# A change to a kernel

A Trainium2 kernel in raw Bass. Each change is traced through the code before it is run; then its result is given, and at the end why.

## The inputs

From the reference program:

~~~python
kernel_name = 'mk_sandwich_d2_jaxref_r4_0d4db4'
~~~

The reference program's inputs, by name, type and shape:

~~~text
L0_attn_x: float32 [2, 2048, 256]
L0_attn_rms1_w: float32 [256]
L0_attn_rms2_w: float32 [256]
L0_attn_W_in: float32 [1024, 256]
L0_attn_conv_w: float32 [512, 1, 4]
L0_attn_conv_b: float32 [512]
L0_attn_W_xproj: float32 [96, 512]
L0_attn_W_dt: float32 [512, 64]
L0_attn_b_dt: float32 [512]
L0_attn_A_log: float32 [512, 16]
L0_attn_D_skip: float32 [512]
L0_attn_W_out: float32 [256, 512]
L0_attn_W_router: float32 [8, 256]
L0_attn_gate_w: float32 [8, 512, 256]
L0_attn_up_w: float32 [8, 512, 256]
L0_attn_down_w: float32 [8, 256, 512]
L0_ffn_W_r: float32 [256, 256]
L0_ffn_W_k: float32 [256, 256]
L0_ffn_W_v: float32 [256, 256]
L0_ffn_mu_r: float32 [256]
L0_ffn_mu_k: float32 [256]
L1_attn_w_qkv: float32 [768, 256]
L1_attn_b_qkv: float32 [768]
L1_attn_w_o: float32 [256, 256]
L1_attn_b_o: float32 [256]
L1_ffn_ln1_weight: float32 [256]
L1_ffn_ln1_bias: float32 [256]
L1_ffn_ln2_weight: float32 [256]
L1_ffn_ln2_bias: float32 [256]
L1_ffn_qkv_weight: float32 [384, 256]
L1_ffn_proj_weight: float32 [256, 256]
L1_ffn_router_weight: float32 [8, 256]
L1_ffn_moe_w1: float32 [8, 256, 512]
L1_ffn_moe_w2: float32 [8, 512, 256]
~~~

## The kernel

This version passes the check below. Parts that the changes do not touch are left out, as marked.

~~~python
import concourse.bass as bass
from concourse import mybir
from contextlib import ExitStack
fp32 = mybir.dt.float32
bf16 = mybir.dt.bfloat16
i32 = mybir.dt.int32
u32 = mybir.dt.uint32
ALU = mybir.AluOpType
ACT = mybir.ActivationFunctionType
AX = mybir.AxisListType
P = 128
D = 256
DC = D // P
B, L = 2, 2048
TILES = B * L // P
BT = L // P
ED = 512
EC = ED // P
NS = 16
# ... lines 20 to 22 left out
TJ = T // P
NB = L // T
# ... lines 25 to 32 left out
def lin(unit, per, off):
    a, b, i = unit
    return per * b + off if i is None else i * (per * a) + (per * b + off)
class Link:
    def __init__(self, eng, sem, base=0, pad=None):
        self.eng, self.sem, self.n, self.base, self.pad = eng, sem, 0, base, pad
# ... lines 39 to 50 left out
    def sb(self, name, shape, dt=fp32):
        return self.ctx.enter_context(self.nc.sbuf_tensor(f"{self.tag}_{name}", shape, dt))
    def ps(self, name, shape, dt=fp32):
        return self.ctx.enter_context(self.nc.psum_tensor(f"{self.tag}_{name}", shape, dt))
    def sem(self, name):
        s = self.nc.alloc_semaphore(name=f"{self.tag}_{name}")
        self.sems.append(s)
        return s
# ... lines 59 to 73 left out
        self.MV2 = m.sb("mean_var2", [P, TILES, 2])
        self.RS = m.sb("rstd", [P, TILES])
        self.RS2 = m.sb("rstd2", [P, TILES])
        self.zero2 = m.sb("zero2", [P, DC])
        self.ln2_w = m.sb("ln2_w", [P, DC])
        self.ln2_b = m.sb("ln2_b", [P, DC])
        self.top = m.sb("top", [P, TILES, 2])
        self.token = m.sb("token", [P, NP], u32)
        self.pair = m.sb("pair", [P, NP], u32)
        self.plan = m.sb("plan", [1, NP], i32)
def init_phase(nc, per):
    with ExitStack() as ctx:
        s = Mem(nc, ctx, "i", per.sems).sem("ident")
        block = ctx.enter_context(nc.Block())
        @block.gpsimd
        def _(pool):
            pool.memset(per.ident[:], 0.0).then_inc(s, 1)
            pool.wait_ge(s, 1)
            pool.affine_select(out=per.ident[:], in_=per.ident[:], compare_op=ALU.not_equal, fill=1.0,
                               base=0, pattern=[[-1, P]], channel_multiplier=1).then_inc(s, 1)
            pool.memset(per.MU[:], 0.0).then_inc(s, 1)
            pool.memset(per.zero2[:], 0.0).then_inc(s, 1)
            pool.wait_ge(s, 4)
def mamba_phase(nc, io, per):
    H, LG, R2, ident = per.H, per.LG, per.R2, per.ident
    NBUF = 4
    with ExitStack() as ctx:
        m = Mem(nc, ctx, "a", per.sems)
        w_z = m.sb("w_z", [P, DC, ED])
        w_x = m.sb("w_x", [P, KC, DC, ED])
        w_proj = m.sb("w_proj", [P, EC, R + 2 * NS])
        w_dt = m.sb("w_dt", [R, ED])
        w_out = m.sb("w_out", [P, EC, D])
        w_router = m.sb("w_router", [P, DC, E])
        rms1 = m.sb("rms1", [P, DC])
        conv_b = m.sb("conv_b", [P, EC])
        b_dt = m.sb("b_dt", [P, EC])
        d_skip = m.sb("d_skip", [P, EC])
        a_log = m.sb("a_log", [P, EC, NS])
# ... lines 113 to 119 stand in the diff
        pv = m.sb("pv", [P, TJ, 2])
        neg = m.sb("neg", [P, TJ])
        pw = [m.sb(f"pw{s}", [P, TJ, 2]) for s in range(2)]
        nb = [m.sb(f"nb{s}", [P, TJ, 2]) for s in range(2)]
        st2 = m.sb("st2", [P, TJ, 6])
        mv2 = m.sb("mv2", [P, TJ, 2])
# ... lines 126 to 131 stand in the diff
        xc = [m.sb(f"xc{s}", [P, EC, T]) for s in range(2)]
        z = [m.sb(f"z{s}", [P, EC, T]) for s in range(2)]
        delta = [m.sb(f"delta{s}", [P, EC, T]) for s in range(2)]
        u = [m.sb(f"u{s}", [P, EC, T]) for s in range(2)]
        b_bc = m.sb("b_bc", [P, NBUF, T])
        c_tok = [m.sb(f"c_tok{s}", [P, TJ, NS]) for s in range(2)]
# ... lines 138 to 144 stand in the diff
        hT_ps = [m.ps(f"h_ps{k}", [P, ED]) for k in range(2)]
        fx = m.ps("fx", [P, T])
        fy = m.ps("fy", [P, T])
        s_w = m.sem("weights")
        s_wm = m.sem("conv_weights")
        s_wx = m.sem("tap_weights")
        s_x = m.sem("x_loaded")
        s_xr = m.sem("x_rest_loaded")
        s_rows = m.sem("rows_normed")
        s_rst = m.sem("rows_stored")
        s_const = m.sem("constants")
        s_prep = m.sem("prepared")
        s_mv = m.sem("moments")
        s_pv = m.sem("variance")
        s_rt = m.sem("rstd")
        s_pw = m.sem("shift")
        s_mv2 = m.sem("moments2")
        s_ms = m.sem("meansq")
        s_rr = m.sem("rms")
        s_hn = m.sem("hn")
        s_xn = m.sem("layer_norm")
        s_halo = m.sem("halo")
        s_full = {"X": m.sem("x_task_full"), "Y": m.sem("y_task_full")}
        s_free = {"X": m.sem("x_task_free"), "Y": m.sem("y_task_free")}
        s_zc = m.sem("z_silu")
        s_xc = m.sem("xc")
        s_bst = m.sem("b_rows_stored")
        s_bl = [m.sem(f"b_loaded{k}") for k in range(NBUF)]
        s_sp = m.sem("softplus_parts")
        s_q = m.sem("softplus_rounded")
        s_fix = m.sem("softplus_fix")
        s_sub = m.sem("softplus_fixed")
        s_ln = m.sem("ln")
        s_delta = m.sem("delta")
        s_u = m.sem("u")
        s_da = m.sem("dA")
        s_dbx = m.sem("dBx")
        s_scan = m.sem("scan")
# ... lines 183 to 189 stand in the diff
        s_yg = m.sem("last_y_gated")
        s_h1 = m.sem("x1_copied")
        s_d = m.sem("dve_chain")
        s_a = m.sem("act_chain")
        s_p = m.sem("pool_chain")
        EARLY = {2: ["f1"], 3: ["xc0.1"], 4: ["xc0.3"], 5: ["xc1.0"], 6: ["xc1.3"], 7: ["xc2.2"], 8: ["xc3.1"],
                 11: ["d2", "d3"], 12: ["o0"], 13: ["z0"], 14: ["z3"], 15: ["r"]}
        LATE = {1: ["y0", "f0"], 2: ["y1", "xc0.0"], 3: ["y2", "xc0.2"], 4: ["y3"], 5: ["xc1.1", "xc1.2"], 6: ["xc2.0", "xc2.1"],
                7: ["xc2.3", "xc3.0"], 8: ["xc3.2", "xc3.3"], 9: ["dt"], 10: ["d0", "d1"], 11: ["ct"], 12: ["o1"], 13: ["z1", "z2"],
                14: ["g0", "g1"]}
        MID_ACT = {1: ["norms"], 2: ["f1"], 10: ["dt"], 11: ["d2", "d3", "exp"], 13: ["z0"], 14: ["x1", "z2", "z3"]}
        END_ACT = {0: ["moments"], 1: ["f0"], 4: ["xc0"], 5: ["own"], 6: ["xc1"], 7: ["xc2"], 8: ["silus"], 10: ["d0", "d1"],
                   11: ["round", "ct"], 12: ["ln"], 13: ["z1"], 14: ["g0", "g1"], 15: ["rows"]}
        LEAD, SHORT = 2, (13, 14)
        ON_X = ("f0", "f1", "xc0", "xc1", "xc3", "d0", "d2", "ct", "o1", "z1", "z3", "g1")
        FRONT = ["f0", "f1", "xc0", "xc1", "xc2", "xc3", "dt", "d0", "d1", "d2", "d3", "ct", "z0", "z1", "z2", "z3"]
        def side(name):
            return "X" if name.split(".")[0] in ON_X else "Y"
        def first_parts(names, b):
            return [t.split(".")[0] for t in names if side(t) == b and ("." not in t or t.endswith(".0"))]
        SEQ = {b: [t for n in range(NS) for t in first_parts(EARLY.get(n, []) + LATE.get(n, []), b)] for b in "XY"}
# ... lines 211 to 217 stand in the diff
                return FSEQ[b].index(name) + 1
            return lin(U, len(SEQ[b]), len(FSEQ[b]) + SEQ[b].index(name) + 1)
        def h2T_of(s):
            return acc[s][:, 0:DC, :]
        def loaded(U, n):
            return lin(U, 16 * (NS // NBUF), 16 * (n // NBUF + 1))
        def turned(U, n, j):
            return lin(U, NS * TJ, TJ * n + j + 1 + TURNED)
        def summed_count(U, n, j):
# ... lines 227 to 234 stand in the diff
        PER_D = 2 * (2 + 2)
        SCANNED, TURNED, KEPT = EC, 8, 2 * NS
        def unit(i, hf):
            return (2, hf, i)
        def after(U):
            return (U[0], U[1] + 1, U[2])
        def before(U):
            return (U[0], U[1] - 1, U[2])
        block = ctx.enter_context(nc.Block())
        @block.sync
        def _(sp):
            xv = io["L0_attn_x"].rearrange("b (j p) d -> p (b j) d", p=P)
            sp.dma_start(H[:, 0:TJ, :], xv[:, 0:TJ, :]).then_inc(s_x, 16)
            sp.dma_start(w_m, io["w_in"][:, :, 0:ED]).then_inc(s_wm, 16)
            sp.dma_start(taps[:], io["conv_w"]).then_inc(s_wm, 16)
            for t, n in ((rms1, "rms1"), (conv_b, "conv_b"), (w_proj, "w_proj0"), (w_dt, "w_dt"), (b_dt, "b_dt"),
                         (a_log, "a_log"), (d_skip, "d_skip"), (w_out, "w_out"), (per.rms2, "rms2"), (w_router, "w_router0")):
                sp.dma_start(t[:], io[n]).then_inc(s_w, 16)
            sp.dma_start(w_z[:], io["w_in"][:, :, ED:]).then_inc(s_w, 16)
            for t0, t1 in ((BT, BT + TJ), (TJ, BT), (BT + TJ, TILES)):
                sp.dma_start(H[:, t0:t1, :], xv[:, t0:t1, :]).then_inc(s_xr, 16)
            rv = io["norm_rows"].rearrange("(t p) d -> p t d", p=P)
            sp.sem_inc(s_rst, 16)
            def store_b(s, q):
                rows = slice(q * NS // 2, (q + 1) * NS // 2)
                sp.dma_start(io["b_rows"][s, rows, :], dbc[R + q * NS // 2:R + (q + 1) * NS // 2, :]).then_inc(s_bst, 16)
            def load_b(n, s):
                sp.dma_start(b_bc[:, n % NBUF, :], io["b_rows"][s, n:n + 1, :].broadcast_to([P, T])).then_inc(s_bl[n % NBUF], 16)
            sp.wait_ge(s_free["Y"], FSEQ["Y"].index("dt") + 1)
            for q in range(2):
                store_b(0, q)
            sp.wait_ge(s_bst, 32)
            for n in range(NBUF):
                load_b(n, 0)
            with sp.Fori(0, NB) as i:
                for hf in range(2):
                    U = unit(i, hf)
                    F = after(U)
                    for n in range(NS):
                        if n == NS - NBUF:
                            sp.wait_ge(s_free["Y"], count("dt", U))
                            store_b(1 - hf, 0)
                        sp.wait_ge(s_dbx, lin(U, 2 * NS, 2 * n + 2))
                        if n == NS - NBUF:
                            store_b(1 - hf, 1)
                            sp.wait_ge(s_bst, lin(F, 32, 32))
                        load_b((n + NBUF) % NS, hf if n + NBUF < NS else 1 - hf)
                        if n == NS - 1:
                            tile0 = i * TJ + (BT - TJ if hf == 0 else 0)
                            sp.wait_ge(s_rows, lin(U, 1, 1))
                            sp.dma_start(rv[:, bass.ds(tile0, TJ), :], x1[:]).then_inc(s_rst, 16)
            for k in range(NBUF):
                sp.wait_ge(s_bl[k], 16 * (2 * NB * (NS // NBUF) + 1))
            sp.wait_ge(s_rows, 2 * NB + 1)
            sp.dma_start(rv[:, TILES - TJ:, :], x1[:]).then_inc(s_rst, 16)
            sp.wait_ge(s_rst, 16 * (2 * NB + 2))
        @block.gpsimd
        def _(pool):
# ... lines 293 to 302 stand in the diff
                pool.wait_ge(s_rt, lin(F, 1, 1))
                pool.tensor_tensor(nb[s][:], pw[s][:], neg[:].unsqueeze(2).broadcast_to([P, TJ, 2]), ALU.mult).then_inc(s_pw, 1)
            def front_u(F, s, q):
                half = slice(2 * q, 2 * q + 2)
                pool.wait_ge(s_delta, lin(F, 2, q + 1))
                pool.tensor_tensor(u[s][:, half, :], delta[s][:, half, :], xc[s][:, half, :], ALU.mult).then_inc(s_u, 1)
            def rms(tile0, nth):
                pool.wait_ge(s_mv2, nth(1))
                pool.tensor_tensor(ms[:], mv2[:, :, 0], mv2[:, :, 0], ALU.mult).then_inc(s_ms, 1)
                pool.wait_ge(s_ms, nth(3) + -2)
                pool.tensor_tensor(ms[:], ms[:], eps_rms[:], ALU.add).then_inc(s_ms, 1)
                pool.wait_ge(s_ms, nth(3) + -1)
                pool.tensor_tensor(ms[:], ms[:], mv2[:, :, 1], ALU.add).then_inc(s_ms, 1)
                pool.wait_ge(s_ms, nth(3))
                pool.tensor_tensor(R2[:, bass.ds(tile0, TJ)], ms[:], halfneg[:, :, 0], ALU.pow).then_inc(s_rr, 1)
            def product(U, n, q, s):
                k, width = n % NBUF, 1 if n in SHORT else 2
                for c in range(2 * q, 2 * q + 2, width):
# ... lines 321 to 335 stand in the diff
            for q in range(2):
                front_u(F0, 0, q)
                if q == 0:
                    pool.wait_ge(s_bl[0], 16)
                pool.wait_ge(s_u, q + 1)
                product(F0, 0, q, 0)
            for n in range(1, LEAD):
                pool.wait_ge(s_bl[n], 16)
                for q in range(2):
                    product(F0, n, q, 0)
            with pool.Fori(0, NB) as i:
                for hf in range(2):
                    U = unit(i, hf)
                    F = after(U)
                    tile0 = i * TJ + (BT - TJ if hf == 0 else 0)
                    for n in range(NS):
                        if n == 1:
                            front_power(F, 1 - hf)
                        ahead = n + LEAD
                        if ahead == NS:
                            pool.wait_ge(s_u, lin(F, 2, 2))
                        pool.wait_ge(s_turn, lin(U, NS * TJ, TJ * (ahead - 2) + TURNED))
                        pool.wait_ge(s_carry, lin(U, NS, ahead - 2 + KEPT))
# ... lines 359 to 365 stand in the diff
                            pool.wait_ge(s_xc, lin(F, 1, 1))
                            pool.wait_ge(s_free[side("xc3")], count("xc3", U))
# ... lines 368 to 375 stand in the diff
            link = Link(act, s_a)
            def moments(F):
                act.wait_ge(s_mv, lin(F, 1, 1))
                act.activation(neg[:], mv[:, :, 0], ACT.Copy, scale=-1.0)
                act.activation(pv[:, :, 0], mv[:, :, 1], ACT.Copy, bias=EPS_LN)
                act.activation(pv[:, :, 1], mv[:, :, 1], ACT.Copy, scale=1.0 + EPS_RMS, bias=EPS_LN * EPS_RMS).then_inc(s_pv, 1)
            def row(tile):
                return H[:, bass.ds(tile, 1), :].rearrange("p a d -> p (a d)")
            def norms(tile0, s):
                for j in range(TJ):
                    last = act.activation(hn[:, j, :], row(tile0 + j), ACT.Identity, scale=pw[s][:, j, 1:2], bias=nb[s][:, j, 1:2])
                last.then_inc(s_hn, 1)
            def layer_norms(tile0, s):
                for j in range(TJ):
                    last = act.activation(row(tile0 + j), row(tile0 + j), ACT.Identity, scale=pw[s][:, j, 0:1], bias=nb[s][:, j, 0:1])
                last.then_inc(s_xn, 1)
            def evac(name, U, F, s, silu=False):
                b = side(name)
                ps = fx if b == "X" else fy
                done = s_free[b]
                act.wait_ge(s_full[b], count(name, U))
                k = int(name[-1]) if name[-1].isdigit() else 0
                if name in ("f0", "f1"):
                    act.activation(hT[:, k, KC - 1:], ps[:], ACT.Copy, scale=rms1[:, k:k + 1]).then_inc(done, 1)
                    if name == "f1":
                        act.wait_ge(s_free[side("f0")], count("f0", U))
                        act.wait_ge(s_free[side("f1")], count("f1", U))
                        act.activation(hT[:, :, 0:KC - 1], halo[s][:], ACT.Copy).then_inc(s_halo, 1)
                        act.wait_ge(s_halo, lin(F, 2, 1))
                        act.activation(halo[s][:], hT[:, :, T:], ACT.Copy).then_inc(s_halo, 1)
                elif name[:2] == "xc":
                    if silu:
                        act.activation(xc[s][:, k, :], ps[:], ACT.Silu, bias=conv_b[:, k:k + 1]).then_inc(done, 1)
                    else:
                        act.activation(xc[s][:, k, :], ps[:], ACT.Copy).then_inc(done, 1)
                elif name[0] == "z":
                    act.activation(z[s][:, k, :], ps[:], ACT.Copy).then_inc(done, 1)
                elif name == "dt":
                    if U is not None:
                        act.wait_ge(s_bst, lin(U, 32, 32))
                    act.activation(dbc[:], ps[0:R + 2 * NS, :], ACT.Copy).then_inc(done, 1)
                elif name[0] == "d":
                    act.activation(u[s][:, k, :], ps[:], ACT.Abs, bias=b_dt[:, k:k + 1]).then_inc(s_sp, 1)
                    act.activation(delta[s][:, k, :], ps[:], ACT.Relu, bias=b_dt[:, k:k + 1]).then_inc(done, 1)
                elif name == "ct":
                    act.activation(c_tok[s][:], ps[:, 0:TJ * ROWS].rearrange("p (a n) -> p a n", n=ROWS)[:, :, R + NS:],
                                   ACT.Copy).then_inc(done, 1)
                elif name in ("g0", "g1"):
                    act.activation(h2T_of(s)[:, k, :], ps[:], ACT.Copy, scale=per.rms2[:, k:k + 1]).then_inc(done, 1)
            def copy_x1(tile0):
                for j in range(TJ):
                    last = act.activation(x1[:, j, :], H[:, bass.ds(tile0 + j, 1), :].rearrange("p a d -> p (a d)"), ACT.Copy)
                last.then_inc(s_h1, 1)
            def norm_rows(tile0):
                for j in range(TJ):
                    last = act.activation(x1[:, j, :], H[:, bass.ds(tile0 + j, 1), :].rearrange("p a d -> p (a d)"), ACT.Copy,
                                          scale=R2[:, bass.ds(tile0 + j, 1)])
                last.then_inc(s_rows, 1)
            def silus(U, F, s):
                for name in ("z2", "z3"):
                    act.wait_ge(s_free[side(name)], count(name, before(U)))
                act.activation(z[1 - s][:], z[1 - s][:], ACT.Silu).then_inc(s_zc, 1)
                for c in range(EC - 1):
                    act.wait_ge(s_free[side(f"xc{c}")], count(f"xc{c}", U))
                    last = act.activation(xc[s][:, c, :], xc[s][:, c, :], ACT.Silu, bias=conv_b[:, c:c + 1])
                last.then_inc(s_xc, 1)
                evac("xc3", U, F, s, silu=True)
            def softplus_exp(F, s):
                act.wait_ge(s_sp, lin(F, EC + 1, EC))
                act.activation(u[s][:], u[s][:], ACT.Exp, scale=-1.0).then_inc(s_sp, 1)
            def softplus_round(F, s):
                act.wait_ge(s_sp, lin(F, EC + 1, EC + 1))
                act.activation(acc[s][:].rearrange("p a b -> p (a b)"), u[s][:].rearrange("p a b -> p (a b)"), ACT.Copy,
                               bias=1.0).then_inc(s_q, 1)
            def softplus_ln(F, s):
                act.wait_ge(s_fix, lin(F, 2, 2))
                act.activation(u[s][:], u[s][:], ACT.Ln, bias=1.0).then_inc(s_ln, 1)
            def factor(U, n, c, s):
                k = n % NS
                act.wait_ge(s_scan, lin(U, NS * EC, (n - 1) * EC + c + 1 + SCANNED))
                act.activation(dA[c][:], delta[s][:, c, :], ACT.Exp, scale=a_neg[:, c, k:k + 1]).then_inc(s_da, 1)
            def weighted(U, n, j, s):
                if j not in OFF:
                    return
                act.wait_ge(s_turn, turned(U, n, j))
                k = (n - 1) % NS
                if n == 1:
# ... lines 463 to 470 stand in the diff
            act.wait_ge(s_pw, 1)
            norms(0, 0)
            act.wait_ge(s_w, N_WEIGHTS)
            act.wait_ge(s_prep, N_PREP - 1 - EC)
            act.sem_inc(s_zc, 1)
            act.sem_inc(s_part, NO)
            for name in FRONT:
                if name == "xc0":
                    link(act.activation(a_neg[:], a_log[:], ACT.Exp))
                    act.activation(a_neg[:], a_neg[:], ACT.Copy, scale=-1.0).then_inc(s_prep, 1)
                    for c in range(EC):
                        act.activation(diag_d[:, c, :], ident[:], ACT.Copy, scale=d_skip[:, c:c + 1]).then_inc(s_prep, 1)
                if name == "ct":
                    softplus_exp(F0, 0)
                    softplus_round(F0, 0)
                if name == "z0":
                    softplus_ln(F0, 0)
                    for c in range(EC):
                        act.wait_ge(s_delta, c // 2 + 1)
                        act.activation(dA[c][:], delta[0][:, c, :], ACT.Exp, scale=a_neg[:, c, 0:1]).then_inc(s_da, 1)
                evac(name, None, F0, 0, silu=True)
                if name == "xc3":
                    for b in "XY":
                        act.wait_ge(s_free[b], max(FSEQ[b].index(t) for t in ("xc2", "xc3") if t in FSEQ[b]) + 1)
                    act.sem_inc(s_xc, 1)
            for b in "XY":
                act.wait_ge(s_free[b], len(FSEQ[b]))
            with act.Fori(0, NB) as i:
                for hf in range(2):
                    U = unit(i, hf)
                    F = after(U)
                    tile0 = i * TJ + (BT - TJ if hf == 0 else 0)
                    def task(name):
                        if name == "exp":
                            softplus_exp(F, 1 - hf)
                        elif name == "round":
                            softplus_round(F, 1 - hf)
                        elif name == "ln":
                            softplus_ln(F, 1 - hf)
                        elif name == "x1":
                            copy_x1(tile0)
                        elif name == "moments":
                            moments(F)
                        elif name == "norms":
                            norms(i * TJ + (BT if hf == 0 else TJ), 1 - hf)
                        elif name == "own":
                            layer_norms(i * TJ + BT * hf, hf)
                        elif name == "rows":
                            norm_rows(tile0)
                        elif name == "silus":
                            silus(U, F, 1 - hf)
                        else:
                            evac(name, U, F, 1 - hf)
                    for n in range(NS):
                        here = hf if n else 1 - hf
                        there = hf if n + 1 < NS else 1 - hf
                        if n == NS - 1:
                            act.wait_ge(s_delta, lin(F, 2, 2))
# ... lines 529 to 539 stand in the diff
                            task(name)
                        factor(U, n + 1, 1, there)
                        weighted(U, n, 3, here)
                        if n == 15:
                            act.wait_ge(s_rr, lin(U, 1, 1))
                        factor(U, n + 1, 2, there)
                        for name in END_ACT.get(n, []):
                            task(name)
                        factor(U, n + 1, 3, there)
            end = (0, 2 * NB, None)
            for j in OFF:
                weighted(end, 0, j, 1)
            act.wait_ge(s_free["Y"], len(FSEQ["Y"]) + 2 * NB * len(SEQ["Y"]) + 2)
            act.wait_ge(s_rst, 16 * (2 * NB + 1))
            copy_x1(TILES - TJ)
            for name in ("g0", "g1"):
                k = int(name[-1])
                act.wait_ge(s_full["Y"], len(FSEQ["Y"]) + 2 * NB * len(SEQ["Y"]) + 3 + k)
                act.activation(h2T_of(1)[:, k, :], fy[:], ACT.Copy, scale=per.rms2[:, k:k + 1]).then_inc(s_free["Y"], 1)
            act.wait_ge(s_rr, 2 * NB + 1)
            norm_rows(TILES - TJ)
        @block.vector
        def _(dve):
            dve.memset(hs[NBUF - 1][:], 0.0).then_inc(s_prep, 1)
            link = Link(dve, s_d, 0, pad)
            def stats(tile0):
                for j in range(TJ):
                    last = dve.bn_stats(st[:, j, :], H[:, tile0 + j, :])
                link(last, padded=True)
                for j in range(TJ):
                    last = dve.bn_aggr(mv[:, j, :], st[:, j, :])
                last.then_inc(s_mv, 1)
            def flat(t, q):
                return t[:].rearrange("p a b -> p (a b)")[:, q * 2 * T:(q + 1) * 2 * T]
            def softplus_fix(F, s):
                dve.wait_ge(s_q, lin(F, 1, 1))
                for q in range(2):
                    dve.scalar_tensor_tensor(out=flat(acc[s], q), in0=flat(acc[s], q), scalar=-1.0, in1=flat(u[s], q),
                                             op0=ALU.add, op1=ALU.subtract).then_inc(s_fix, 1)
            def softplus_sub(F, s):
                for q in range(2):
                    dve.wait_ge(s_fix, lin(F, 2, q + 1))
                    dve.tensor_tensor(flat(delta[s], q), flat(delta[s], q), flat(acc[s], q), ALU.subtract).then_inc(s_sub, 1)
# ... lines 583 to 596 left out
            def rms_stats(tile0, x1):
# ... lines 598 to 601 left out
                dve.wait_ge(s_x1, x1)
# ... lines 603 to 609 left out
            def summed(U, n, j, s):
                if j not in ON:
# ... lines 612 to 615 left out
                if k == 0:
                    if j == 0:
                        dve.wait_ge(s_free[side("ct")], count("ct", before(U)))
                    dve.tensor_scalar(acc[s][:, j, :], hT_ps[j % 2][:], weight, None, ALU.mult).then_inc(s_acc, 1)
                    return
                dve.wait_ge(s_acc, lin(U, NS * ND, ND * (n - 1) + ON.index(j) + 1 + ND))
                dve.scalar_tensor_tensor(out=acc[s][:, j, :], in0=hT_ps[j % 2][:], scalar=weight,
                                         in1=acc[s][:, j, :], op0=ALU.mult, op1=ALU.add).then_inc(s_acc, 1)
# ... lines 624 to 627 left out
            for k in range(KC):
                last = dve.tensor_tensor(w_x[:, k, :, :], w_m, taps[:, k:k + 1, :].broadcast_to([P, DC, ED]), ALU.mult)
            last.then_inc(s_wx, 1)
            dve.memset(c_tok[1][:], 0.0).then_inc(s_prep, 1)
            for s in range(2):
                dve.memset(halo[s][:], 0.0).then_inc(s_prep, 1)
            dve.memset(carry[:], 0.0).then_inc(s_carry, KEPT)
            dve.sem_inc(s_scan, SCANNED)
            dve.sem_inc(s_acc, ND)
# ... lines 637 to 639 left out
            dve.wait_ge(s_free[side("ct")], FSEQ[side("ct")].index("ct") + 1)
            dve.wait_ge(s_prep, N_PREP)
# ... lines 642 to 691 left out
            end = (0, 2 * NB, None)
            for j in ON:
                summed(end, 0, j, 1)
# ... lines 695 to 709 left out
        def _(pe):
            pe.sem_inc(s_turn, TURNED)
            def output(ps, c, s):
                pe.matmul(ps[:], diag_d[:, c, :], xc[s][:, c, :], start=True, stop=False)
                for j in range(TJ):
                    last = pe.matmul(ps[:, j * P:(j + 1) * P], acc[s][:, j, c * P:(c + 1) * P], ident[:],
                                     start=False, stop=j == TJ - 1)
                return last
            def run(name, U, F, s, ps, part_=None):
                k = int(name[-1]) if name[-1].isdigit() else 0
                if name in ("f0", "f1"):
                    pe.wait_ge(s_hn, lin(F, 1, 1))
                    for j in range(TJ):
                        last = pe.transpose(ps[:, j * P:(j + 1) * P], hn[:, j, k * P:(k + 1) * P], ident[:])
                elif name[:2] == "xc":
                    for q in range(KC) if part_ is None else (part_,):
                        for d in range(DC):
                            last = pe.matmul(ps[:], w_x[:, q, d, k * P:(k + 1) * P], hT[:, d, q:q + T],
                                             start=q == 0 and d == 0, stop=q == KC - 1 and d == DC - 1)
                elif name[0] == "z":
                    for d in range(DC):
                        last = pe.matmul(ps[:], w_z[:, d, k * P:(k + 1) * P], hT[:, d, KC - 1:], start=d == 0, stop=d == DC - 1)
                elif name == "dt":
                    pe.wait_ge(s_xc, lin(F, 1, 1))
                    for c in range(EC):
                        last = pe.matmul(ps[0:R + 2 * NS, :], w_proj[:, c, :], xc[s][:, c, :], start=c == 0, stop=c == EC - 1)
                elif name == "ct":
                    for j in range(TJ):
                        last = pe.transpose(ps[:, j * ROWS:(j + 1) * ROWS], dbc[:, j * P:(j + 1) * P], ident[0:ROWS, 0:ROWS])
                elif name[0] == "d":
                    last = pe.matmul(ps[:], w_dt[:, k * P:(k + 1) * P], dbc[0:R, :], start=True, stop=True)
                elif name[0] == "y":
                    last = output(ps, k, s)
                elif name in ("o0", "o1"):
                    for j in range(2):
                        for c in range(EC):
                            last = pe.matmul(ps[:, j * D:(j + 1) * D], z[s][:, c, (2 * k + j) * P:(2 * k + j + 1) * P],
                                             w_out[:, c, :], start=c == 0, stop=c == EC - 1)
                elif name in ("g0", "g1"):
                    for j in range(TJ):
                        last = pe.transpose(ps[:, j * P:(j + 1) * P], x1[:, j, k * P:(k + 1) * P], ident[:])
                elif name == "r":
                    for j in range(TJ):
                        for d in range(DC):
                            last = pe.matmul(ps[:, j * E:(j + 1) * E], h2T_of(s)[:, d, j * P:(j + 1) * P],
                                             w_router[:, d, :], start=d == 0, stop=d == DC - 1)
                return last
            def task(name, U, F, s):
                whole, _, part_ = name.partition(".")
                b = side(name)
                if part_ in ("", "0"):
                    if not (U is None and count(whole, U) == 1):
                        pe.wait_ge(s_free[b], count(whole, U) + -1)
                    if whole == "xc0":
                        pe.wait_ge(s_halo, lin(F, 2, 2))
                    if whole in ("d0", "ct"):
# ... lines 766 to 772 stand in the diff
                        pe.wait_ge(s_h1, lin(U, 1, 1))
                    if whole == "r":
                        for g in ("g0", "g1"):
                            pe.wait_ge(s_free[side(g)], count(g, U))
                last = run(whole, U, F, s, fx if b == "X" else fy, int(part_) if part_ else None)
                if part_ in ("", str(KC - 1)):
                    last.then_inc(s_full[b], 1)
            def turn(U, n, j):
                q, m_ = (j - 2, n) if j >= 2 else (j + 2, n - 1)
                if q in ON:
                    pe.wait_ge(s_acc, lin(U, NS * ND, ND * m_ + ON.index(q) + 1 + ND))
                else:
                    pe.wait_ge(s_part, lin(U, NS * NO, NO * m_ + OFF.index(q) + 1 + NO))
                if j == 0:
                    pe.wait_ge(s_scan, lin(U, NS * EC, n * EC + SCANNED))
                for c in range(EC):
                    last = pe.transpose(hT_ps[j % 2][:, c * P:(c + 1) * P], hs[(n - 1) % NBUF][:, c, j * P:(j + 1) * P], ident[:])
                last.then_inc(s_turn, 1)
            F0 = (0, 0, None)
            pe.wait_ge(s_w, N_WEIGHTS)
            pe.wait_ge(s_wx, 1)
            for name in FRONT:
                task(name, None, F0, 0)
            pe.wait_ge(s_prep, N_PREP)
            with pe.Fori(0, NB) as i:
                for hf in range(2):
                    U = unit(i, hf)
                    F = after(U)
                    for n in range(NS):
                        turn(U, n, 0)
                        turn(U, n, 1)
                        for name in EARLY.get(n, []):
                            task(name, U, F, 1 - hf)
                        turn(U, n, 2)
                        turn(U, n, 3)
                        for name in LATE.get(n, []):
                            task(name, U, F, 1 - hf)
            end = (0, 2 * NB, None)
# ... lines 811 to 817 stand in the diff
            pe.wait_ge(s_yg, EC)
            y_end = len(FSEQ["Y"]) + 2 * NB * len(SEQ["Y"])
            for q, name in enumerate(("o0", "o1", "g0", "g1", "r")):
                pe.wait_ge(s_free["Y"], y_end + q)
                if name == "g0":
                    pe.wait_ge(s_h1, 2 * NB + 1)
                run(name, None, F0, 1, fy).then_inc(s_full["Y"], 1)
def routing_phase(nc, io, per, tag, load_weights):
    LG = per.LG
    G = TILES * E
    CH = 4
    PT = PAIRS // CH
    with ExitStack() as ctx:
        m = Mem(nc, ctx, tag, per.sems)
        mx = m.sb("mx", [P, TILES])
        prob = m.sb("prob", [P, TILES, E])
        rsum = m.sb("rsum", [P, TILES])
        v8 = m.sb("v8", [P, TILES, 8])
        i8 = m.sb("i8", [P, TILES, 8], u32)
        idx = m.sb("idx", [P, TILES, 2])
        lane = m.sb("lane", [P, E])
        one_hot = [m.sb(f"one_hot{k}", [P, TILES, E]) for k in range(2)]
        picks = m.sb("picks", [P, TILES, E], bf16)
        before = m.sb("before", [P, P], bf16)
        ones = m.sb("ones", [P, P], bf16)
        onesf = m.sb("onesf", [P, TILES])
        upto = m.sb("upto", [P, E, TILES])
        pos = m.sb("pos", [P, TILES, E])
        cnt = m.sb("cnt", [P, E])
        cnt_i = m.sb("cnt_i", [P, E], i32)
        tiles_f = m.sb("tiles_f", [P, E])
        cum = m.sb("cum", [P, E])
        base = m.sb("base", [P, E])
        hit = m.sb("hit", [P, TILES, E])
        slot_f = m.sb("slot_f", [P, PAIRS])
        slot_i = m.sb("slot_i", [P, 2, PAIRS], i32)
        col = m.sb("col", [P, PAIRS], bf16)
        row = m.sb("row", [P, PAIRS], bf16)
        lanes = m.sb("lanes", [P, P], bf16)
        number = m.sb("number", [P, PAIRS], bf16)
        part = m.sb("part", [P, 1])
# ... lines 859 to 886 left out
        def _(pool):
# ... lines 888 to 894 left out
            pool.iota(part[:], pattern=[[0, 1]], base=0, channel_multiplier=1, allow_small_or_imprecise_dtypes=True).then_inc(s_c, 1)
# ... lines 896 to 900 left out
        def _(act):
# ... lines 902 to 904 left out
            for q in range(CH):
                t = slice(q * PT, (q + 1) * PT)
                act.wait_ge(s_col, q + 1)
                act.activation(marks[:, t, 0, :], in_col[:, t, :], ACT.Copy, scale=part[:, 0:1]).then_inc(s_lane, 1)
# ... lines 909 to 1199 left out
    def add(self, dve, link, U, s, t0, old=None):
        x = self.x
        dve.wait_ge(self.s_sc, lin(U, 1, 1))
        dve.tensor_tensor(x[:, bass.ds(t0, TJ), :], x[:, bass.ds(t0, TJ), :] if old is None else old, self.r[s][:],
                          ALU.add).then_inc(self.s_x, 1)
        dve.wait_ge(self.s_x, lin(U, 1, 1))
        link.carry_wait()
        if not self.again:
            return
        for j in range(TJ):
            last = dve.bn_stats(self.st2[:, j, :], x[:, t0 + j, :])
        link(last, padded=True)
        for j in range(TJ):
            last = dve.bn_aggr(self.agg2[:, j, :], self.st2[:, j, :])
        link(last, padded=True)
        dve.tensor_copy(self.per.MV[:, bass.ds(t0, TJ), :], self.agg2[:])
        last = dve.tensor_scalar(self.v2[s][:, 0, :], self.agg2[:, :, 1], EPS_LN, None, ALU.add)
        if self.twice:
            last = dve.tensor_scalar(self.v2[s][:, 1, :], self.agg2[:, :, 1], 1.0 + EPS_LN, EPS_LN * EPS_LN, ALU.mult, ALU.add)
        last.then_inc(self.s_v2, 1)
# ... lines 1220 to 1279 left out
            def add(u):
                if x_in is not None:
                    dve.wait_ge(s_xl[u % 2], 16 * (u // 2 + 1))
                res.add(dve, link, (0, u, None), u % 2, u * TJ, xl[u % 2][:] if x_in is not None else None)
# ... lines 1284 to 1508 left out
            def add(k, u, old, r):
                t = slice(u * TJ, (u + 1) * TJ)
                dve.wait_ge(s_sc[k], u + 1)
                dve.tensor_tensor(flat(x[:, t, :]), flat(old), flat(r), ALU.add).then_inc(s_x[k], 1)
                dve.wait_ge(s_x[k], u + 1)
                link.carry_wait()
                for q, j in enumerate(tiles(u)):
                    last = dve.bn_stats(st[:, q, :], x[:, j, :])
                link(last, padded=True)
                for q, j in enumerate(tiles(u)):
                    last = dve.bn_aggr(per.MV[:, j, :], st[:, q, :])
                last.then_inc(s_v2[k], 1)
# ... lines 1521 to 1703 left out
def attend_phase(nc, io, per, x):
# ... lines 1705 to 1710 left out
    with ExitStack() as ctx:
# ... lines 1712 to 1734 left out
        part = m.sb("part", [P, 2, Q, D])
# ... lines 1736 to 1783 left out
        s_rst = [m.sem(f"rows_stored{s}") for s in range(2)]
# ... lines 1785 to 1797 left out
        def _(sp):
# ... lines 1799 to 1803 left out
            for k in range(N):
                sp.wait_ge(s_n2, k + 1)
                for b in range(B):
                    t0 = b * BT + k * Q
                    sp.dma_start(rows[:, t0:t0 + Q, :], n2[k % 2][:, b * Q:(b + 1) * Q, :]).then_inc(s_rst[k % 2], 16)
            for s in range(2):
                sp.wait_ge(s_rst[s], 32 * (N // 2))
# ... lines 1811 to 1914 left out
        def _(dve):
# ... lines 1916 to 1965 left out
            for n in range(N + LATE_R):
# ... lines 1967 to 1983 left out
                if has(o):
                    dve.wait_ge(s_d, c_pr)
                    for q in range(Q):
                        hk = slice(q * NHEAD, (q + 1) * NHEAD)
                        dve.tensor_tensor(heads(part[:, 0, q, :]), group(qkv[o % 2][:, q, D + 3 * KV:]), probs(pr[:, 0, hk]), ALU.mult)
                        last = dve.tensor_tensor(heads(part[:, 1, q, :]), group(qkv[o % 2][:, q, D + KV:D + 2 * KV]), probs(pr[:, 1, hk]),
                                                 ALU.mult)
                    c_part = mark(last)
                if has(o):
                    dve.wait_ge(s_d, c_part)
                    dve.tensor_tensor(att[o % 2][:, Q:, :], part[:, 0], part[:, 1], ALU.add).then_inc(s_att, 1)
# ... lines 1995 to 1998 left out
                if has(k):
                    dve.wait_ge(s_r2, k + 1)
                    if k >= 2:
                        dve.wait_ge(s_rst[k % 2], 32 * (k // 2))
# ... lines 2003 to 2130 left out
def _layout(inputs):
# ... lines 2132 to 2141 left out
    o["conv_w"] = np.ascontiguousarray(np.broadcast_to(g["L0_attn_conv_w"][:, 0, :].T, (128, KC, ED)))
# ... lines 2143 to 2220 left out
~~~

## The check

Each version is built for the chip and then run in the instruction-level simulator with its race detector on. The run must end, and the outputs must be finite and agree with the reference within bounds. A version can fail by a data race, a semaphore race, a deadlock, NaN or inf, wrong values, a read of memory that it has not written, or a refusal by the build. The simulator fills memory that was never written with NaN and refuses most reads of bytes that still belong to an earlier tile.

## Change 1, to the kernel above

~~~diff
--- before.py
+++ after.py
@@ -113,7 +113,6 @@
         a_neg = m.sb("a_neg", [P, EC, NS])
         diag_d = m.sb("diag_d", [P, EC, P])
         halfneg = m.sb("halfneg", [P, TJ, 2])
-        hn = m.sb("hn", [P, TJ, D])
         mv = m.sb("mv", [P, TJ, 2])
         st = m.sb("st", [P, TJ, 6])
         pad = m.sb("pad", [P, 8])
@@ -126,6 +125,7 @@
         ms = m.sb("ms", [P, TJ])
         eps_rms = m.sb("eps_rms", [P, TJ])
         x1 = m.sb("x1", [P, TJ, D])
+        hn = x1
         dbc = m.sb("dbc", [R + 2 * NS, T])
         hT = m.sb("hT", [P, DC, KC - 1 + T])
         halo = [m.sb(f"halo{s}", [P, DC, KC - 1]) for s in range(2)]
@@ -138,7 +138,7 @@
         hs = [m.sb(f"hs{k}", [P, EC, T]) for k in range(NBUF)]
         carry = m.sb("carry", [P, 2, EC, NS])
         acc = [m.sb(f"acc{s}", [P, TJ, ED]) for s in range(2)]
-        part = m.sb("part", [P, TJ // 2, ED])
+        part = m.sb("part", [P, 2, TJ // 2, ED])
         w_m = hs[0][:, 0:DC, :]
         taps = hs[1]
         dA = [m.ps(f"dA{c}", [P, T]) for c in range(EC)]
@@ -183,7 +183,8 @@
         s_turn = m.sem("h_transposed")
         s_acc = m.sem("summed_by_dve")
         s_part = m.sem("weighted_by_act")
-        s_add = m.sem("summed_by_pool")
+        s_add = m.sem("summed_by_transfers")
+        s_go = m.sem("ready_to_sum")
         s_carry = m.sem("carry")
         s_x1 = m.sem("x1")
         s_yl = m.sem("last_y")
@@ -211,7 +212,7 @@
         FSEQ = {b: [t for t in FRONT if side(t) == b] for b in "XY"}
         OFF = (1, 3)
         ON = tuple(j for j in range(TJ) if j not in OFF)
-        ND, NO, ADDS = len(ON), len(OFF), len(OFF) * (NS - 1)
+        ND, NO, ADDS = len(ON), len(OFF), NS - 1
         def count(name, U):
             b = side(name)
             if U is None:
@@ -227,8 +228,8 @@
             return lin(U, NS * ND, ND * n + ON.index(j) + 1 + ND)
         def part_count(U, n, j):
             return lin(U, NS * NO, NO * n + OFF.index(j) + 1 + NO)
-        def added_count(U, n, j):
-            return lin(U, ADDS, NO * (n - 1 if n > 1 else 0) + OFF.index(j) + 1 + NO)
+        def added_count(U, n, back=0):
+            return lin(U, 16 * ADDS, 16 * ((n - 1 if n > 1 else 0) + 3 - back))
         ROWS = R + 2 * NS
         N_WEIGHTS = 16 * 11
         N_PREP = 1 + EC + 7
@@ -293,10 +294,14 @@
             pool.memset(halfneg[:], -0.5).then_inc(s_const, 1)
             pool.memset(eps_rms[:], EPS_RMS).then_inc(s_const, 1)
             pool.memset(z[1][:], 0.0).then_inc(s_prep, 1)
-            pool.memset(acc[1][:], 0.0).then_inc(s_prep, 1)
+            pool.memset(acc[1][:], 0.0).then_inc(s_const, 1)
             pool.memset(xc[1][:], 0.0).then_inc(s_prep, 1)
-            pool.sem_inc(s_add, NO)
-            pool.wait_ge(s_const, 2)
+            pool.memset(part[:], 0.0).then_inc(s_const, 1)
+            pool.wait_ge(s_const, 4)
+            pool.sem_inc(s_prep, 1)
+            for k in range(2):
+                pool.dma_start(acc[1][:, OFF[0]:TJ:2, :], part[:, k], accum_op=ALU.add).then_inc(s_add, 16)
+                pool.wait_ge(s_add, 16 * (k + 1))
             def front_power(F, s):
                 pool.wait_ge(s_pv, lin(F, 1, 1))
                 pool.tensor_tensor(pw[s][:], pv[:], halfneg[:], ALU.pow).then_inc(s_rt, 1)
@@ -321,15 +326,13 @@
                     w = slice(c, c + width)
                     last = pool.tensor_tensor(hs[k][:, w, :], u[s][:, w, :], b_bc[:, k:k + 1, :].broadcast_to([P, width, T]), ALU.mult)
                 last.then_inc(s_dbx, 1)
-            def add(U, n, j, s):
-                if j not in OFF or n == 1:
+            def add(U, n, s):
+                if n == 1:
                     return
-                pool.wait_ge(s_part, part_count(U, n, j))
-                if n == 0:
-                    pool.wait_ge(s_add, added_count(U, 0, j) + -NO)
-                elif n > 2:
-                    pool.wait_ge(s_add, added_count(U, n - 1, j))
-                pool.tensor_tensor(acc[s][:, j, :], acc[s][:, j, :], part[:, j // 2, :], ALU.add).then_inc(s_add, 1)
+                pool.wait_ge(s_part, part_count(U, n, OFF[-1]))
+                pool.wait_ge(s_add, added_count(U, n, 1))
+                pool.sem_inc(s_go, 1)
+                pool.dma_start(acc[s][:, OFF[0]:TJ:2, :], part[:, n % 2], accum_op=ALU.add).then_inc(s_add, 16)
             F0 = (0, 0, None)
             front_power(F0, 0)
             pool.wait_ge(s_xc, 1)
@@ -359,7 +362,7 @@
                         pool.wait_ge(s_bl[ahead % NBUF], loaded(U, ahead))
                         for q in range(2):
                             product(U, ahead, q, hf if ahead < NS else 1 - hf)
-                            add(U, n, 2 * q + 1, hf if n else 1 - hf)
+                        add(U, n, hf if n else 1 - hf)
                         if n == 14:
                             rms(tile0, lambda per_: lin(U, per_, per_))
                         if n == NS - 3:
@@ -368,8 +371,7 @@
                             for q in range(2):
                                 front_u(F, 1 - hf, q)
             end = (0, 2 * NB, None)
-            for j in OFF:
-                add(end, 0, j, 1)
+            add(end, 0, 1)
             rms(TILES - TJ, lambda per_: per_ * (2 * NB + 1))
         @block.scalar
         def _(act):
@@ -463,8 +465,9 @@
                     act.wait_ge(s_free[side("ct")], count("ct", before(U)))
                     to = acc[s][:, j, :]
                 else:
-                    act.wait_ge(s_add, added_count(U, 0, j) + -NO if n == 0 else added_count(U, n - 1, j))
-                    to = part[:, j // 2, :]
+                    if j == OFF[0]:
+                        act.wait_ge(s_add, added_count(U, n - 2) if n > 3 else added_count(U, 0, (2, None, 0, 1)[n]))
+                    to = part[:, n % 2, j // 2, :]
                 act.activation(to, hT_ps[j % 2][:], ACT.Copy, scale=c_tok[s][:, j, k:k + 1]).then_inc(s_part, 1)
             F0 = (0, 0, None)
             moments(F0)
@@ -529,11 +532,11 @@
                         weighted(U, n, 1, here)
                         factor(U, n + 1, 0, there)
                         if n == 1:
+                            act.wait_ge(s_rst, lin(U, 16, 16))
                             act.wait_ge(s_pw, lin(F, 1, 1))
                         if n == 14:
                             for o in ("o0", "o1"):
                                 act.wait_ge(s_free[side(o)], count(o, U))
-                            act.wait_ge(s_rst, lin(U, 16, 16))
                         act.activation(carry[:, here, :, (n - 1) % NS], hs[(n - 1) % NBUF][:, :, T - 1],
                                        ACT.Copy).then_inc(s_carry, 1)
                         for name in MID_ACT.get(n, []):
@@ -766,7 +769,7 @@
                         pe.wait_ge(s_free[side("dt")], count("dt", U))
                     if whole == "y0":
                         pe.wait_ge(s_acc, lin(U, NS * ND, 2 * ND))
-                        pe.wait_ge(s_add, lin(U, ADDS, 2 * NO))
+                        pe.wait_ge(s_add, added_count(U, 0))
                     if whole == "o0":
                         pe.wait_ge(s_free[side("y3")], count("y3", U))
                     if whole == "g0":
@@ -811,7 +814,7 @@
             for j in range(TJ):
                 turn(end, 0, j)
             pe.wait_ge(s_acc, lin(end, NS * ND, 2 * ND))
-            pe.wait_ge(s_add, lin(end, ADDS, 2 * NO))
+            pe.wait_ge(s_add, added_count(end, 0))
             pe.wait_ge(s_da, 2 * NB * NS * EC + EC)
             for c in range(EC):
                 output(dA[c], c, 1).then_inc(s_yl, 1)
~~~

### Trace

1. The hunks, in order.
 - `hn` loses its own tensor and becomes `hn = x1`, the same shape [P, TJ, D].
 - `part` grows to [P, 2, TJ // 2, ED].
 - `s_add` is renamed and `s_go` is new.
 - `ADDS` becomes NS - 1, and `added_count` now counts in 16s.
 - The Pool prologue moves the acc[1] memset to `s_const`, adds a memset of `part`, a `sem_inc(s_prep, 1)` and two accumulating DMAs.
 - Pool `add` becomes one DMA for both OFF tiles and is called once per n.
 - ACT `weighted` gets a new wait and writes slot n % 2.
 - ACT's `s_rst` wait moves from n == 14 to n == 1.
 - PE's y0 wait and its end wait use `added_count`.

2. Sizes. With T = 512 (its line is left out; the [P, T] PSUM tiles and `tuple(j for j in range(TJ) if j not in OFF)` with OFF = (1, 3) fit it), TJ = 4, NB = 4 and ON = (0, 2). `hn` frees 4·256·4 = 4096 bytes per partition. `part` gains 2·512·4 = 4096 bytes. The net growth is zero.

3. Is the new operand legal? `acc[s][:, OFF[0]:TJ:2, :]` is 1:4:2, so tiles 1 and 3: shape [128, 2, 512]. `part[:, n % 2]` is [128, 2, 512]. Both are fp32 in SBUF with the partition in dim 0. Accumulation during a DMA needs the Pool queue, by the Trainium skill's DMA page, and `pool.dma_start` is on it. No destination element is named twice, and no cast occurs.

4. Prologue. `s_const` gets halfneg, eps_rms, acc[1] and part: 4, matching `wait_ge(s_const, 4)`. So both operands of the first DMA are written. `s_prep` still gets three increments from Pool (z[1], xc[1], the sem_inc). DVE gives 4 (hs, c_tok, two halos) and ACT gives 1 + 4. The sum is 12 = N_PREP. ACT's early wait for 7 needs exactly DVE's 4 and Pool's 3. Closed.

5. Do two DMAs ever share `s_add` in flight? The DMA page warns that partial increments of two can fill one count, and that an accumulate loses another write of its bytes. In the prologue each DMA is waited for: 16, then 32. In the loop `add` waits for `added_count(U, n, 1)`.
 - Unit 0, n = 0: 16·(3 - 1) = 32, then the DMA gives 48.
 - n = 2: 16·(1 + 3 - 1) = 48, then 64.
 - n = 15: 16·16 = 256, then 272 = 32 + 240.
 - Unit 1, n = 0: 240 + 32 = 272, then 288.
 Every add waits for the one before it in full, and n = 1 returns without a DMA. The count is never ambiguous.

6. Is `part` filled before the DMA reads it? `part_count(U, n, 3)` is 2n + 4 in unit 0. `s_part` starts at 2 and each n adds two, n = 1 included: after n = 0 it is 4, after n = 2 it is 8. Reaching 8 also covers n = 1, where ACT writes acc directly, so the n = 2 accumulate meets finished bases.

7. Does ACT overwrite a `part` slot still being read? The wait stands at j == 1, and j == 3 follows it on ACT.
 - n = 0, slot 0, last reader n = 14 of the previous unit: it completes at 240b + 16. The wait is index 2, so 16·1 + 240b. In unit 0 that is 16, the prologue DMA of slot 0.
 - n = 2: the reader is n = 0 at 48; back 0 gives 48.
 - n = 3: slot 1's reader is the previous n = 15 at 240b + 32; back 1 gives 32. In unit 0 this is the second prologue DMA.
 - n = 4: `added_count(U, 2)` = 64, add n = 2. n = 15: `added_count(U, 13)` = 16·15 = 240, add n = 13.
 Each value matches. The None entry belongs to n = 1, which takes the acc branch.

8. Who else touches acc while a DMA runs? DVE sums tiles 0 and 2, disjoint bytes. PE's y0 at LATE 1 waits for 240b + 48, the n = 0 add into acc[1 - hf]; later adds go to acc[hf]. ACT's `softplus_round` into acc[1 - hf] at n = 11 stands after ACT's own n = 2 wait for that same count. The g and r use of tiles 0 and 1 precedes the next n = 1 write through PE's later turn and `s_turn`. Ordered.

9. Could the new waits form a cycle? PE at n = 1 wants add 0. Pool issues it after the products for ahead = 2 and after `s_part` 4, which needs turns (U, 0, 1) and (U, 0, 3); PE issues these before. ACT at n wants add n - 2, whose `s_part` came from ACT two trips before. Moving the add behind both products only delays a single tile's add. `sem_inc(s_go, 1)` has no waiter and blocks nothing.

10. The alias. `x1` is used by norms at n = 1, f0 and f1 transposes, copy_x1 at n = 14, g0 and g1, norm_rows at n = 15, and the SP store. Does norms overwrite rows still being stored? The moved wait, `lin(U, 16, 16)`, stands in n == 1 before MID_ACT's "norms". In unit 0, 16 is SP's sem_inc. In unit 1, 32 needs unit 0's store; SP issues it at its n = 15 after `s_rows` 1, which ACT gave at its n = 15. SP's earlier waits there concern products that Pool finished at n = 13. No cycle.

11. Does copy_x1 overwrite `hn` under PE? ACT's evac of f0 and f1 waits for both `s_full` counts at n = 1 and 2. norm_rows comes after evac of g0 and g1. The prologue's f0 and f1 are evacuated before the loop. The end copy_x1 waits for 16·(2NB + 1) = 144, the eighth loop store. Closed.

12. End. ACT's wait is 1920 + 16, add's is 1952 = 32 + 8·240, and the DMA gives 1968. PE waits for 1920 + 48 = 1968. Target s = 1 is the last unit's acc. PE thus retires the last DMA before the phase ends.

13. DVE lines 583 to 691 are partly left out; printed lines show no other caller of `added_count`. The riskiest new access is ACT's rewrite of `part[:, n % 2]` under an accumulating DMA, closed by the `act.wait_ge(s_add, ...)` line checked in step 7. The next is norms writing `x1`, closed by `act.wait_ge(s_rst, lin(U, 16, 16))` at n == 1. No fault stands, so the forecast is a pass.

Verdict before the run: it passes the check (chance of passing: 86 in 100).

### Result

The version passed the check. It also gave the right result on a Trainium2 chip.

## Why change 1 passed

A near version was refused by the build:

~~~text
AssertionError: ran out of SBUF while allocating tensor a_part (dt.float32[128, 2, 2, 512]); need 8192B, have 6432B (base=222912, top=229344)
  line 2215, in kernel: program(nc, io)
  line 2186, in program: mamba_phase(nc, io, per)
  line 141, in mamba_phase: part = m.sb("part", [P, 2, TJ // 2, ED])
  line 52, in sb: return self.ctx.enter_context(self.nc.sbuf_tensor(f"{self.tag}_{name}", shape, dt))
~~~

From that version to this one:

~~~diff
--- before.py
+++ after.py
@@ -114,5 +114,4 @@
         diag_d = m.sb("diag_d", [P, EC, P])
         halfneg = m.sb("halfneg", [P, TJ, 2])
-        hn = m.sb("hn", [P, TJ, D])
         mv = m.sb("mv", [P, TJ, 2])
         st = m.sb("st", [P, TJ, 6])
@@ -127,4 +126,5 @@
         eps_rms = m.sb("eps_rms", [P, TJ])
         x1 = m.sb("x1", [P, TJ, D])
+        hn = x1
         dbc = m.sb("dbc", [R + 2 * NS, T])
         hT = m.sb("hT", [P, DC, KC - 1 + T])
@@ -185,4 +185,5 @@
         s_part = m.sem("weighted_by_act")
         s_add = m.sem("summed_by_transfers")
+        s_go = m.sem("ready_to_sum")
         s_carry = m.sem("carry")
         s_x1 = m.sem("x1")
@@ -294,8 +295,12 @@
             pool.memset(eps_rms[:], EPS_RMS).then_inc(s_const, 1)
             pool.memset(z[1][:], 0.0).then_inc(s_prep, 1)
-            pool.memset(acc[1][:], 0.0).then_inc(s_prep, 1)
+            pool.memset(acc[1][:], 0.0).then_inc(s_const, 1)
             pool.memset(xc[1][:], 0.0).then_inc(s_prep, 1)
-            pool.sem_inc(s_add, 32)
-            pool.wait_ge(s_const, 2)
+            pool.memset(part[:], 0.0).then_inc(s_const, 1)
+            pool.wait_ge(s_const, 4)
+            pool.sem_inc(s_prep, 1)
+            for k in range(2):
+                pool.dma_start(acc[1][:, OFF[0]:TJ:2, :], part[:, k], accum_op=ALU.add).then_inc(s_add, 16)
+                pool.wait_ge(s_add, 16 * (k + 1))
             def front_power(F, s):
                 pool.wait_ge(s_pv, lin(F, 1, 1))
@@ -327,4 +332,5 @@
                 pool.wait_ge(s_part, part_count(U, n, OFF[-1]))
                 pool.wait_ge(s_add, added_count(U, n, 1))
+                pool.sem_inc(s_go, 1)
                 pool.dma_start(acc[s][:, OFF[0]:TJ:2, :], part[:, n % 2], accum_op=ALU.add).then_inc(s_add, 16)
             F0 = (0, 0, None)
@@ -527,9 +533,9 @@
                         factor(U, n + 1, 0, there)
                         if n == 1:
+                            act.wait_ge(s_rst, lin(U, 16, 16))
                             act.wait_ge(s_pw, lin(F, 1, 1))
                         if n == 14:
                             for o in ("o0", "o1"):
                                 act.wait_ge(s_free[side(o)], count(o, U))
-                            act.wait_ge(s_rst, lin(U, 16, 16))
                         act.activation(carry[:, here, :, (n - 1) % NS], hs[(n - 1) % NBUF][:, :, T - 1],
                                        ACT.Copy).then_inc(s_carry, 1)
~~~

The change holds because the doubled `part` is paid for by sharing `x1`. The message gives the need: 8192 bytes for `part`, so `TJ // 2` is 2 and TJ is 4, with 6432 left. The separate `hn` of [P, TJ, D] costs 4·256·4 = 4096 bytes and is allocated before `part`. Writing `hn = x1` leaves 6432 + 4096 = 10528, so `part` fits with 2336 to spare.

The price is that `norms` now writes the rows that the sync queue stores. At n == 1, `act.wait_ge(s_rst, lin(U, 16, 16))` stands before the MID_ACT task "norms". Unit 0 needs 16, the initial `sem_inc`. Unit 1 needs 32, which unit 0's store completes. The DMA page of the Trainium skill gives the rule: only the full 16 says that a DMA's data has landed. The near version had that wait at n == 14, early enough for `copy_x1` alone. With the alias and the late wait, `norms` could overwrite rows in flight (likely a data race; not run).

The rows' other readers are passed too: `f0` and `f1` are evacuated by n = 2, before `copy_x1` at n = 14, and `norm_rows` follows `g0` and `g1`. The near run proves only the space failure.

The trace in hindsight. Steps 2, 7 and 10 decided it: equal bytes traded, each `part` slot waited for, and the store wait before "norms". Step 9 is false where it says "ACT at n wants add n - 2": at n = 3 the wait is 240b + 32, the previous unit's n = 15, since n = 1 issues no add. The conclusion survives. The other numbers recount correctly. T = 512 rested on a left-out line; the message's 8192 bytes confirms TJ = 4. The left-out vector lines that step 13 mentions are settled only as far as this passing run and the chip result go.

To carry over. When a buffer is aliased to make room for a larger one, check the bytes freed before the failing allocation, and check that the wait on the old buffer's last outgoing transfer stands before the alias's first write in the loop, not just before the old name's write.
